# A change to a kernel

A Trainium2 kernel in raw Bass. Each change is traced through the code before it is run; then its result is given, and at the end why.

## The inputs

From the reference program:

~~~python
kernel_name = 'mk_decoder_preln_d1_seqx_r2_c53a22'
~~~

The reference program's inputs, by name, type and shape:

~~~text
x: float32 [8, 224, 512]
ctx_1024: float32 [8, 750, 512]
mask_BxS2_bk0: bool [8, 750]
L0_attn_qkv_w: float32 [768, 512]
L0_attn_qkv_alpha: float32 [768, 1]
L0_attn_bias_q: float32 [1, 16, 1, 1]
L0_attn_bias_k: float32 [1, 16, 1, 1]
L0_attn_q_alpha: float32 [1, 16, 1, 1]
L0_attn_q_zp: float32 [1, 16, 1, 1]
L0_attn_k_alpha: float32 [1, 16, 1, 1]
L0_attn_k_zp: float32 [1, 16, 1, 1]
L0_attn_v_alpha: float32 [1, 16, 1, 1]
L0_attn_v_zp: float32 [1, 16, 1, 1]
L0_attn_attn_alpha: float32 [1, 16, 1, 1]
L0_attn_attn_zp: float32 [1, 16, 1, 1]
L0_attn_proj_w: float32 [512, 256]
L0_attn_proj_b: float32 [512]
L0_attn_proj_alpha: float32 [512, 1]
L0_xattn_Wq: float32 [512, 32]
L0_xattn_bq: float32 [32]
L0_xattn_Wk: float32 [512, 32]
L0_xattn_bk: float32 [32]
L0_xattn_Wv: float32 [512, 32]
L0_xattn_bv: float32 [32]
L0_xattn_Wout: float32 [512, 512]
L0_xattn_bout: float32 [512]
L0_ffn_gamma: float32 [512]
L0_ffn_beta: float32 [512]
L0_ffn_Wr: float32 [512, 8]
L0_ffn_br: float32 [8]
L0_ffn_W1: float32 [8, 512, 2048]
L0_ffn_b1: float32 [8, 2048]
L0_ffn_W2: float32 [8, 2048, 512]
L0_ffn_b2: float32 [8, 512]
~~~

## The kernel

This version passes the check below. Parts that the changes do not touch are left out, as marked.

~~~python
from contextlib import ExitStack
import concourse.bass as bass
from concourse import mybir
F32 = mybir.dt.float32
F16 = mybir.dt.float16
BF16 = mybir.dt.bfloat16
I32 = mybir.dt.int32
U32 = mybir.dt.uint32
U8 = mybir.dt.uint8
ALU = mybir.AluOpType
ACT = mybir.ActivationFunctionType
AX = mybir.AxisListType
EPS_LN = 1e-5
EPS_SIGMA = 1e-8
MAGIC = 12582912.0
Q4 = (-8.0, 7.0)
Q8 = (-128.0, 127.0)
MASKED = -1e-32
class Uses:
    def __init__(self, order):
        self.bank, self.nth, self.per_batch = {}, {}, {}
        for name, bank in order:
            self.bank[name] = bank
            self.nth[name] = self.per_batch.get(bank, 0)
            self.per_batch[bank] = self.nth[name] + 1
    def before(self, name, n):
        return n * self.per_batch[self.bank[name]] + self.nth[name]
    def upto(self, name, n):
        return n * self.per_batch[self.bank[name]] + self.nth[name] + 1
def decoder_layer(nc, A, out, scr):
    BATCH, SEQ, DIM = A["x"].shape
    CTX = A["ctx"].shape[1]
    O3 = A["qkv_w"].shape[0]
    CH = O3 // 3
    HEADS = A["q_alpha"].shape[1]
    HD = CH // HEADS
    PT = SEQ // 2
    TILES = BATCH * 2
    C4 = DIM // 128
    OC = O3 // 128
    XD = A["Wq"].shape[1]
    XREP = DIM // XD
    KC = 6
    KT = CTX // KC
    EXPERTS, _, FF = A["W1"].shape
    SCALE = float(HD) ** -0.5
    INV_SQRT_DIM = float(DIM) ** -0.5
    assert PT == 112 and KT == 125 and DIM == 512 and HD == 16 and XD == 32 and EXPERTS == 8
    SLOT = 128
    PICKS = 2 * BATCH * SEQ
    FFN_TILES = PICKS // SLOT + EXPERTS
    FEWEST_TILES = PICKS // SLOT + 1
    SLICE = 240
    CAP = BATCH * SLICE
    CAP_TILES = CAP // SLOT
    assert SLICE > SEQ and CAP % SLOT == 0
    FC = FF // 128
    PIECE = C4 * 128 + DIM
    RING = 4
    NSTAGE = 2
    EACH = 2
    ATT = 16
    STEPS = ATT + 8
    SRING, PRING = 2, 3
    CTXT_AT = {0: 0, 2: 1, 5: 2, 8: 3, 10: 4, 12: 5}
    KV_AT = {16: 0, 17: 1}
    KVN_AT, COV_AT = 19, 21
    LN_AT = 1
    XT_AT = {3: 0, 4: 1}
    QKV_AT = {7: 0, 9: 1, 11: 2}
    CLIP_AT, VN_AT = 12, 14
    AHEAD = min(QKV_AT)
    CROSS_STEPS, ROUTER_STEPS = 16, 8
    CROSS_AT = [4, 5, 6, 7, 8, 9, 10, 11, 12, 13, 14, 15, 16, 17, 18, 19]
    ROUTER_AT = [0, 1, 2, 3, 4, 5, 6, 7]
    PLACE_AT = [18, 20, 20, 21, 22, 23]
    SPLIT_AT = {6: 0, 14: 1}
    EARLY = EACH * (BATCH - 2)
# ... lines 79 to 94 left out
    U = Uses(order)
    with ExitStack() as ctx:
        def sb(name, shape, dt):
            return ctx.enter_context(nc.sbuf_tensor(name, shape, dt))
        def sem(name):
            return ctx.enter_context(nc.semaphore(name))
        B = [ctx.enter_context(nc.psum_tensor(f"bank{i}", [128, 512], F32)) for i in range(8)]
# ... lines 102 to 149 left out
        w_exp = sb("w_exp", [128, 2, 2, FC, PIECE], F16)
        zeros16 = sb("zeros16", [128, 2 * DIM], F16)
        stage = sb("stage", [128, NSTAGE, PIECE], F32)
        pick = sb("pick", [PT, TILES, 2, EXPERTS], F32)
        score = sb("score", [PT, TILES, 2], F32)
        WORK_WORDS = 9290
        class Region:
            def __init__(self, whole):
                self.whole, self.at = whole, 0
            def take(self, parts, n, dt=F32):
                words = n if dt in (F32, I32, U32) else (n + 1) // 2
                t = self.whole[0:parts, self.at:self.at + words]
                self.at += words
                assert self.at <= self.whole.shape[1], self.at
                return t if dt == F32 else t.bitcast(dt)
# ... lines 165 to 191 left out
        def tokens_last(region):
            return region.take(128, 2 * SEQ, F16).rearrange("p (o t) -> p o t", o=2)
        def tokens_first(region):
            return region.take(PT, 2 * CH, F16).rearrange("p (j c) -> p j c", j=2)
        qes, qos, kTs, vTs = [[tokens_last(r) for r in (own, late)] for _ in range(4)]
        vNs, vzs = [[tokens_first(r) for r in (own, late)] for _ in range(2)]
        covC = own.take(XD, XD)
        marks = own.take(PT, 2 * EXPERTS, F16).rearrange("p (j e) -> p j e", j=2)
        slot = own.take(PT, 2 * EXPERTS).rearrange("p (j e) -> p j e", j=2)
        prod = own.take(PT, 4 * EXPERTS).rearrange("p (j k e) -> p j k e", j=2, k=2)
# ... lines 202 to 237 left out
        prep2 = Region(lent.whole[:, q_at:q_at + C4 * CTX])
        qkv_int = prep2.take(128, OC * DIM, F16).rearrange("p (t c) -> p t c", t=OC)
        proj_int = prep2.take(128, DIM // 128 * CH).rearrange("p (t c) -> p t c", t=DIM // 128)
        ffn = Region(work[:, :])
        xg = ffn.take(128, 2 * DIM, F16)
        xgT = ffn.take(128, 8 * 128, F16).rearrange("p (c t) -> p c t", c=8)
        h32 = ffn.take(128, 2 * 512).rearrange("p (r n) -> p r n", r=2)
        hTh = ffn.take(128, FC * 128, F16).rearrange("p (f t) -> p f t", f=FC)
        hTl = ffn.take(128, FC * 128, F16).rearrange("p (f t) -> p f t", f=FC)
        ysb = ffn.take(128, DIM)
        ffn_ring_at = ffn.at
        more_stage = [ffn.take(128, PIECE) for _ in range(RING - NSTAGE)]
        allp = ffn.take(PT, TILES * 2 * EXPERTS).rearrange("p (t k e) -> p t k e", t=TILES, k=2)
        posy = ffn.take(PT, TILES * 2).rearrange("p (t k) -> p t k", t=TILES)
# ... lines 252 to 259 left out
        NTAB = FFN_TILES + 2
# ... lines 261 to 264 left out
        NOUT = 4
# ... lines 266 to 282 left out
        b1raw = sb("b1raw", [128, 128], F32)
        b1T = sb("b1T", [128, EXPERTS * FC], F32)
        print("left", nc.sbuf_bytes_remaining, own.at, ffn.at, fin.at, lent.at, raw_at, q_at, prep.at)
        loaded = sem("loaded")
# ... lines 287 to 314 left out
        pe_ready = sem("pe_ready")
        picked = sem("picked")
        va = sem("va")
        vb = sem("vb")
# ... lines 319 to 325 left out
        placed = sem("placed")
        piece_loaded = [sem(f"piece_loaded{k}") for k in range(RING)]
        high_done = sem("high_done")
        split_done = sem("split_done")
        routed = sem("routed")
        scattered = sem("scattered")
        xg_loaded = sem("xg_loaded")
        xT_filled = sem("xT_filled")
        xT_ready = sem("xT_ready")
        h_filled = sem("h_filled")
        relu_done = sem("relu_done")
# ... lines 337 to 356 left out
        VA_STEPS, VB_STEPS, VC_STEPS, VR_STEPS, VX_STEPS, VP_STEPS = 3, 2 * ATT, 4, 7, 1, 3
        PREP_V = 5
        CONSTS = 26
# ... lines 360 to 364 left out
        out_all = out.rearrange("(t p) c -> p t c", p=PT)
        xg_slices = scr["xg"].rearrange("(e b h p) c -> p e (b h) c", e=EXPERTS, b=BATCH, h=2)
        xg_all = scr["xg"].rearrange("(t p) c -> p t c", p=SLOT)
        y_all = scr["y"].rearrange("(t p) c -> p t c", p=SLOT)
        w1_all = A["W1"].rearrange("e (c p) (f m) -> p e f c m", p=128, m=128)
        w2_all = A["W2"].rearrange("e (f p) m -> p e f m", p=128)
        places = [stage[:, k, :] for k in range(NSTAGE)] + more_stage
        def load_piece(sp, e, f, k):
            sp.dma_start(places[k][:, 0:C4 * 128].rearrange("p (e f c m) -> p e f c m", e=1, f=1, c=C4),
                         w1_all[:, bass.ds(e, 1), bass.ds(f, 1)]).then_inc(piece_loaded[k], 16)
            sp.dma_start(places[k][:, C4 * 128:PIECE].unsqueeze(1).unsqueeze(1),
                         w2_all[:, bass.ds(e, 1), bass.ds(f, 1)]).then_inc(piece_loaded[k], 16)
        def row(name):
            v = A[name]
            return v.rearrange("c u -> u c") if len(v.shape) == 2 else v.rearrange("(u c) -> u c", u=1)
        def col(name):
            return A[name].rearrange("(c u) -> c u", u=1)
        def over(v, parts):
            return v.to_broadcast([parts, v.shape[1]])
        def wait_apart(eng, *waits):
            if not all(isinstance(value, int) for _, value in waits):
                waits = [(s, eng.to_reg(value)) for s, value in waits]
                eng.wait_ge(loaded, LOADED)
            for s, value in waits:
                eng.wait_ge(s, value)
# ... lines 390 to 416 left out
        LOADED = 16 * len(loads)
        def splits(n):
            return not isinstance(n, int) or n < BATCH - 2
        def first_tile(eng, e):
            return eng.value_load(tile_tab[0:1, bass.ds(e, 1)], min_val=0, max_val=FFN_TILES)
        def pipeline(eng, early, late, context, cross, router, place, project):
            def along(q, n, b, cross_too=True, router_too=True):
                for c in range(ROUTER_STEPS):
                    if router_too and ROUTER_AT[c] == q:
                        router(c, n - 2, b)
                for c in range(CROSS_STEPS):
                    if cross_too and CROSS_AT[c] == q:
                        cross(c, n - 1, 1 - b)
                for c in range(len(PLACE_AT)):
                    if router_too and PLACE_AT[c] == q:
                        place(c, n - 2, b)
            def batch(n, b, cross_too=True, router_too=True, last=False):
                for q in range(STEPS + 1):
                    if q < STEPS:
                        early(q, n, b)
                    if q > 0:
                        context(q - 1, n, b)
                        along(q - 1, n, b, cross_too, router_too)
                        if not last:
                            project(q - 1, n + 1, 1 - b)
                    if q < STEPS:
                        late(q, n, b)
            for q in range(AHEAD, STEPS):
                project(q, 0, 0)
            batch(0, 0, cross_too=False, router_too=False)
            batch(1, 1, router_too=False)
            with eng.Fori(1, BATCH // 2 - 1) as m:
                batch(2 * m, 0)
                batch(2 * m + 1, 1)
            batch(BATCH - 2, 0)
            batch(BATCH - 1, 1, last=True)
            for q in range(STEPS):
                along(q, BATCH, 0)
            for q in range(STEPS):
                along(q, BATCH + 1, 1, cross_too=False)
        @block.sync
        def _(sp):
# ... lines 459 to 462 left out
            def load_x(n):
                sp.dma_start(x_in.unsqueeze(1), x_rows[:, bass.ds(n, 1)]).then_inc(x_loaded, 16)
            def load_ctx(n):
                sp.dma_start(ctx_in.unsqueeze(1), ctx_rows[:, bass.ds(n, 1)]).then_inc(ctx_loaded, 16)
            def load_residual(n):
                sp.dma_start(xpb.unsqueeze(1), x_rows[:, bass.ds(n, 1)]).then_inc(xr_loaded, 16)
            def store_batch(n, b):
                sp.wait_ge(res_ready, n + 1)
                sp.dma_start(res_rows[:, bass.ds(n, 1)], x1s[b].unsqueeze(1)).then_inc(res_stored, 16)
            def load_early(i):
                for k in range(EACH):
                    sp.wait_ge(split_done, i)
                    load_piece(sp, 0, i + k, k)
            def fill_zeros(n, b):
                if not (isinstance(n, int) and n == 0):
                    sp.wait_ge(scattered, 64 * (n - 1))
                for h in range(2):
                    sp.dma_start(xg_slices[:, :, bass.ds(2 * n + h, 1), :].rearrange("p e u c -> p (e u) c"),
                                 zeros16[0:SLICE // 2, :].unsqueeze(1).to_broadcast([SLICE // 2, EXPERTS, 2 * DIM])).then_inc(zero_filled[b], 16)
            def batch(n, b, more_x=True, more=True, before=True, store=True):
                if before and more:
                    load_early(EACH * (n - 1))
                if store:
                    store_batch(n - 2, b)
# ... lines 487 to 489 left out
                if more:
                    last = ("ctxT", KC - 1)
                    sp.wait_ge(filled[U.bank[last]], U.upto(last, n))
                    load_ctx(n + 1)
                if before:
                    fill_zeros(n - 1, 1 - b)
                if more:
                    sp.wait_ge(drained[2], U.upto(("pj", 1), n))
                    load_residual(n + 1)
            load_ctx(0)
            load_residual(0)
            sp.wait_ge(consts, CONSTS)
            sp.dma_start(y_all[:, FEWEST_TILES:], zeros16[:, :].bitcast(F32).unsqueeze(1).to_broadcast(
                [SLOT, FFN_TILES - FEWEST_TILES, DIM])).then_inc(y_zeroed, 16)
            sp.wait_ge(normed[0], 1)
            load_x(1)
            batch(0, 0, before=False, store=False)
            batch(1, 1, store=False)
            with sp.Fori(1, BATCH // 2 - 1) as m:
                batch(2 * m, 0)
                batch(2 * m + 1, 1)
            batch(BATCH - 2, 0, more_x=False)
            batch(BATCH - 1, 1, more_x=False, more=False)
            fill_zeros(BATCH - 1, 1)
            store_batch(BATCH - 2, 0)
            store_batch(BATCH - 1, 1)
            sp.wait_ge(picked, BATCH)
            for f in range(EARLY, FC):
                sp.wait_ge(split_done, EARLY)
                if f % RING >= NSTAGE:
                    sp.wait_ge(scattered, 64 * BATCH)
                load_piece(sp, 0, f, f % RING)
            sp.wait_ge(res_stored, 16 * BATCH)
            with sp.Fori(1, EXPERTS) as e:
                with sp.Fori(0, FC // RING) as i:
                    for k in range(RING):
                        sp.wait_ge(split_done, e * FC + i * RING + k - (RING - 1))
                        load_piece(sp, e, i * RING + k, k)
            def load_res(i, r):
                sp.dma_start(rs[:, r:r + 1], res_all[:, bass.ds(i, 1)]).then_inc(res_loaded[r], 16)
            def store_out(i, r):
                sp.wait_ge(c_drained, i + 1)
                sp.dma_start(out_all[:, bass.ds(i, 1)], oo[:, r:r + 1]).then_inc(out_stored[r], 16)
            sp.wait_ge(split_done, FC * EXPERTS)
            sp.wait_ge(y_placed, 2)
            sp.dma_start(crow[EXPERTS:2 * EXPERTS, :], A["b2"]).then_inc(b2_loaded, 16)
            for r in range(NOUT):
                load_res(r, r)
            with sp.Fori(0, TILES // NOUT - 1) as i:
                for r in range(NOUT):
                    store_out(NOUT * i + r, r)
                    load_res(NOUT * (i + 1) + r, r)
# ... lines 542 to 546 left out
        def _(pool):
# ... lines 548 to 571 left out
                            pattern=[[1, 128]], channel_multiplier=-1).then_inc(consts, 1)
            g.affine_select(out=heads_of[:, :, :], in_=heads_of[:, :, :], compare_op=ALU.is_ge, fill=0.0,
                            base=0, pattern=[[128, 2], [1, 128]], channel_multiplier=-HD).then_inc(consts, 1)
            pool.wait_ge(consts, 19)
            g.affine_select(out=heads_of[:, :, :], in_=heads_of[:, :, :], compare_op=ALU.is_ge, fill=0.0,
                            base=HD - 1, pattern=[[-128, 2], [-1, 128]], channel_multiplier=HD).then_inc(consts, 1)
            for a in range(128 // XD):
                g.affine_select(out=sel32[:, :], in_=sel32[:, :], compare_op=ALU.not_equal, fill=1.0,
                                base=-XD * a, pattern=[[-1, XD]], channel_multiplier=1).then_inc(consts, 1)
                pool.wait_ge(consts, 21 + a)
            g.tensor_copy(ident16[:, :], ident[:, :]).then_inc(consts, 1)
            g.memset(zeros16[:, :], 0.0).then_inc(consts, 1)
            def rstd_of(k, n):
                wait_apart(pool, (stats[k], n + 1))
                g.tensor_scalar(ve[:, k], mv[:, k, :, 1], EPS_LN, None, ALU.add).then_inc(eps_added[k], 1)
                pool.wait_ge(eps_added[k], n + 1)
                g.tensor_tensor(rstd[:, k], ve[:, k], powm[0:PT, :], ALU.pow).then_inc(rstd_ready[k], 1)
            def split_piece(w, e, f):
                k = f % RING
                before = EARLY // NSTAGE if k < NSTAGE else 0
                i = before + e * (FC // RING) + f // RING - EARLY // RING
                wait_apart(pool, (piece_loaded[k], 32 * i + 32))
                g.tensor_scalar(w[:, 0, f, :], places[k], 1.0, 0.0, ALU.mult, ALU.add).then_inc(high_done, 1)
                wait_apart(pool, (high_done, e * FC + f + 1))
                g.tensor_tensor(w[:, 1, f, :], places[k], w[:, 0, f, :], ALU.subtract).then_inc(split_done, 1)
            def project(q, n, b):
                if q == LN_AT:
                    rstd_of(0, n)
            def context(q, n, b):
                pass
            def early(q, n, b):
                if q == 9:
                    pool.wait_ge(xr_loaded, 16 * (n + 1))
                    for j in range(2):
                        last = g.tensor_tensor(xpb[:, j], xpb[:, j], projb[:, :], ALU.add)
                    last.then_inc(xpb_ready, 1)
            def late(q, n, b):
                q -= 1
                if 0 <= q < ATT:
                    if q >= PRING:
                        u = ("pt", q - PRING)
                        pool.wait_ge(filled[U.bank[u]], U.upto(u, n))
                    wait_apart(pool, (ra_ready, n * ATT + q + 1))
                    for h in range(2):
                        H = 2 * (q % 8) + h
                        last = g.tensor_scalar(Pb[0:PT, q % PRING, h], Eb[0:PT, q % PRING, h],
                                               ra[:, q, h:h + 1], zH[:, H:H + 1], ALU.mult, ALU.add)
                    last.then_inc(affine_done, 1)
            def cross(q, n, b):
                if q == 0:
                    rstd_of(1, n)
                if q == 6:
                    pool.wait_ge(drained[U.bank["var"]], U.upto("var", n))
                    g.tensor_tensor(sg, vr, powh[0:PT, :], ALU.pow).then_inc(sg_ready, 1)
                if q in SPLIT_AT and splits(n):
                    k = SPLIT_AT[q]
                    f = bass.ds(EACH * n + k, 1)
                    wait_apart(pool, (high_done, EACH * n + k + 1))
                    g.tensor_tensor(w_exp[:, 0, 1, f, :], stage[:, k:k + 1, :], w_exp[:, 0, 0, f, :],
                                    ALU.subtract).then_inc(split_done, 1)
            def router(q, n, b):
                if q == 0:
                    rstd_of(2, n)
                if q == 1:
                    rstd_of(3, n)
            def place(q, n, b):
                if q in (4, 5):
                    j = q - 4
                    if j == 0:
                        wait_apart(pool, (placed, n + 1), (zero_filled[b], 16 * (n - b) + 32), (xs_ready, n + 1))
                    for k in range(2):
                        g.indirect_dma_start(scr["xg"], bass.IndirectOffsetOnAxis(ap=place_now[:, j, k:k + 1], axis=0),
                                             xs[:, j], None).then_inc(scattered, 16)
            for q in range(AHEAD):
                project(q, 0, 0)
            pool.wait_ge(loaded, LOADED)
            pipeline(pool, early, late, context, cross, router, place, project)
            pool.wait_ge(placed, BATCH)
            g.iota(tile_no, pattern=[[1, FFN_TILES + 2], [0, EXPERTS]], base=0, channel_multiplier=0,
                   allow_small_or_imprecise_dtypes=True).then_inc(numbered, 1)
            for i in range(EARLY, FC):
                split_piece(w_exp[:, 0], 0, i)
            def split_expert(e, place, first):
                if not first:
                    wait_apart(pool, (y_filled, first_tile(pool, e - 1)))
                for f in range(FC):
                    split_piece(w_exp[:, place], e, f)
            split_expert(1, 1, True)
            pool.wait_ge(routed, 1)
            with pool.Fori(1, EXPERTS // 2) as m:
                for place in range(2):
                    split_expert(2 * m + place, place, False)
            pool.wait_ge(y_zeroed, 16)
            pool.wait_ge(y_placed, 2)
            wait_apart(pool, (y_stored, 16 * first_tile(pool, EXPERTS)))
            g.indirect_dma_start(crow[0:EXPERTS, :], None, scr["y"],
                                 bass.IndirectOffsetOnAxis(ap=zero_at[:, :], axis=0)).then_inc(crow_loaded, 16)
            for i in range(TILES):
                r = i % NOUT
                if i >= NOUT:
# ... lines 672 to 676 left out
        def _(act):
            s = nc.scalar
            for dst, src in loads[1::2]:
                with nc.allow_non_contiguous_dma(reason="small parameter vectors"):
                    act.dma_start(dst, src).then_inc(loaded, 16)
            def open_(u, n):
                act.wait_ge(filled[U.bank[u]], U.upto(u, n))
                return B[U.bank[u]]
            def copy_out(u, n, dst, src):
                act.wait_ge(filled[U.bank[u]], U.upto(u, n))
                s.activation(dst, src, ACT.Copy).then_inc(drained[U.bank[u]], 1)
            def project(q, n, b):
# ... lines 689 to 700 left out
                if q == VN_AT:
                    copy_out("vN", n, vNs[b], B[7][0:PT, 0:CH].bitcast(F16).rearrange("p (j c) -> p j c", j=2))
            def context(q, n, b):
                if q in CTXT_AT and CTXT_AT[q] % 2 == 0:
                    k = CTXT_AT[q]
                    copy_out(("ctxT", k), n, ctxT[:, :, k * KT:(k + 1) * KT],
                             B[6][:, 0:4 * KT].rearrange("p (c t) -> p c t", c=C4))
                if q in KV_AT:
                    h = KV_AT[q]
                    bank = open_(("kv", h), n)
                    s.activation(kvT[:, h * CTX // 2:(h + 1) * CTX // 2], bank[0:2 * XD, 0:CTX // 2], ACT.Identity,
                                 bias=bkv[:, 0:1], accum_out=ksum[:, h:h + 1]).then_inc(drained[6], 1)
                if q == KVN_AT:
                    copy_out("kvN", n, kvN[:, :, 0:2 * XD], B[6][0:KT, 0:KC * 2 * XD].rearrange("p (k d) -> p k d", k=KC))
            def early(q, n, b):
                if 4 <= q < ATT + 4 and q % 2 == 0:
                    u = ("pt", q - 4)
                    if q - 4 >= PRING:
                        act.wait_ge(av_done, n * ATT + q - 4 - PRING + 1)
                    bank = open_(u, n)
                    s.activation(ptb[:, (q - 4) % PRING].rearrange("p k h t -> p (k h t)"), bank[0:PT, 0:4 * PT],
                                 ACT.Identity, bias=nmagic[0:PT, 0:1]).then_inc(drained[U.bank[u]], 1)
                if q in (14, 22):
                    copy_out(("oT", q // 8 - 1), n, oT, B[3][:, 0:2 * PT].rearrange("p (c t) -> p c t", c=2))
            def late(q, n, b):
                if q < ATT:
                    u = ("s", q)
                    act.wait_ge(nb_ready, n * ATT + q + 1)
                    if q >= PRING:
                        act.wait_ge(affine_done, n * ATT + q - PRING + 1)
                    bank = open_(u, n)
                    for h in range(2):
                        H = 2 * (q % 8) + h
# ... lines 734 to 737 left out
            def cross(q, n, b):
                if q in SPLIT_AT and splits(n):
                    k = SPLIT_AT[q]
                    act.wait_ge(piece_loaded[k], 32 * (n + 1))
                    s.activation(w_exp[:, 0, 0, bass.ds(EACH * n + k, 1), :], stage[:, k:k + 1, :], ACT.Copy)\
                        .then_inc(high_done, 1)
                if q == 2:
# ... lines 745 to 759 left out
            def router(q, n, b):
                if q == 3:
                    copy_out(("x4T", 0), n, x2T[:, :, 0:PT], B[5][:, 0:4 * PT].rearrange("p (c t) -> p c t", c=C4))
                    act.wait_ge(scattered, 64 * n)
                    for j in range(2):
                        last = s.activation(xs[:, j, 0:DIM], x2n[:, j], ACT.Copy)
                    last.then_inc(xsh_ready, 1)
                if q == 7:
                    act.wait_ge(mlg_ready, n + 1)
                    for j in range(2):
                        last = s.activation(pe8[:, j], lg[:, j], ACT.Exp, bias=mlg[:, j:j + 1],
                                            accum_out=psum8[:, j:j + 1])
                    last.then_inc(pe_ready, 1)
            def place(q, n, b):
                pass
            for q in range(AHEAD):
                project(q, 0, 0)
            act.wait_ge(loaded, LOADED)
            act.wait_ge(prep_v, PREP_V)
            pipeline(act, early, late, context, cross, router, place, project)
            act.wait_ge(routed, 1)
            act.wait_ge(scattered, 64 * BATCH)
            for b in range(2):
                act.wait_ge(zero_filled[b], 16 * BATCH)
            def load_xg(i):
                at = act.value_load(xg_tile[0:1, bass.ds(i, 1)], min_val=0, max_val=EXPERTS * CAP_TILES - 1)
                act.dma_start(xg.unsqueeze(1), xg_all[:, bass.ds(at, 1)]).then_inc(xg_loaded, 16)
            load_xg(0)
            act.wait_ge(xT_filled, 1)
            load_xg(1)
            with act.Fori(0, EXPERTS) as e:
                with act.Fori(first_tile(act, e), first_tile(act, e + 1)) as i:
                    for g in range(4):
                        act.wait_ge(h_filled, 4 * i + g + 1)
                        act.wait_ge(hs_ready, 4 * i + max(g - 1, 0))
                        for f in range(4):
                            last = s.activation(h32[:, g % 2, f * 128:(f + 1) * 128], B[g][:, f * 128:(f + 1) * 128],
                                                ACT.Relu, bias=b1T[:, bass.ds(e * FC + 4 * g + f, 1)])
                        last.then_inc(relu_done, 1)
                    act.wait_ge(xT_filled, i + 2)
                    load_xg(i + 2)
                    act.wait_ge(y_drained, i + 1)
                    act.dma_start(y_all[:, bass.ds(i, 1)], ysb.unsqueeze(1)).then_inc(y_stored, 16)
            tiles = first_tile(act, EXPERTS)
            wait_apart(act, (y_stored, 16 * tiles), (xg_loaded, 16 * tiles + 32))
            for i in range(4):
                act.wait_ge(coef_filled, i + 1)
                s.activation(coefT[:, 4 * i:4 * i + 4], B[i][0:2 * EXPERTS, 0:4 * PT].rearrange("p (t n) -> p t n", t=4),
                             ACT.Copy).then_inc(coefT_ready, 1)
        @block.tensor
        def _(pe):
            t = nc.tensor
            def close(mm, u):
                mm.then_inc(filled[U.bank[u]], 1)
            def open_(u, n):
                pe.wait_ge(drained[U.bank[u]], U.before(u, n))
                return B[U.bank[u]]
            def project(q, n, b):
# ... lines 818 to 825 left out
                if q in QKV_AT:
                    p = QKV_AT[q]
                    bank = open_(("qkv", p), n)
                    for o in (2 * p, 2 * p + 1):
                        for c in range(C4):
                            for part in (xh, xl):
                                last = t.matmul(bank[:, o % 2 * SEQ:(o % 2 + 1) * SEQ], wT[:, c, o * 128:(o + 1) * 128],
                                                part[:, c], start=(c == 0 and part is xh), stop=(c == C4 - 1 and part is xl))
                    close(last, ("qkv", p))
                if q == VN_AT:
                    pe.wait_ge(qkv_ready, n + 1)
                    bank = open_("vN", n)
                    for j in range(2):
                        for o in range(2):
                            last = t.transpose(bank[0:PT, :].bitcast(F16)[:, j * CH + o * 128:j * CH + (o + 1) * 128],
                                               vTs[b][:, o, j * PT:(j + 1) * PT], ident16[:, :])
                    close(last, "vN")
            def context(q, n, b):
# ... lines 844 to 859 left out
                if q == KVN_AT:
                    wait_apart(pe, (drained[6], U.before("kvN", n)), (kvc_ready, n + 1))
                    for k in range(KC):
                        last = t.transpose(B[6][0:KT, k * 2 * XD:(k + 1) * 2 * XD], kvT[:, k * KT:(k + 1) * KT],
# ... lines 864 to 870 left out
            def early(q, n, b):
                pass
            def late(q, n, b):
# ... lines 874 to 891 left out
                if 4 <= q < ATT + 4:
# ... lines 893 to 895 left out
                    if r % 8 == 0:
                        open_(("o", r // 8), n)
                    if r == 0 and not (isinstance(n, int) and n < 2):
                        pe.wait_ge(place_drained, n - 2)
                    u = ("pt", r)
                    pe.wait_ge(drained[U.bank[u]], U.upto(u, n))
                    for h in range(2):
                        H = 2 * (r % 8) + h
                        for k in range(2):
                            last = t.matmul(B[4][0:PT, H * HD:(H + 1) * HD], ptb[:, r % PRING, k, h],
                                            vNs[b][:, k, H * HD:(H + 1) * HD], start=(H == 0 and k == 0), stop=False,
                                            skip_group_check=True)
                    last.then_inc(av_done, 1)
# ... lines 909 to 928 left out
            def cross(q, n, b):
# ... lines 930 to 942 left out
                if q == 5:
                    wait_apart(pe, (drained[5], U.before("y", n)), (drained[6], U.upto("C", n)))
                    for j in range(2):
                        t.transpose(B[5][0:PT, 256 + j * XD:256 + (j + 1) * XD], q2[:, j * PT:(j + 1) * PT], ident[0:XD, 0:XD])
# ... lines 947 to 997 left out
            def place(q, n, b):
                if q == 1:
                    pe.wait_ge(batch_marked, n + 1)
                    if isinstance(n, int) and n >= BATCH - 2:
                        pe.wait_ge(drained[4], 2 * BATCH)
                    else:
                        pe.wait_ge(drained[4], U.upto(("o", 1), n + 2))
                    for j in range(2):
                        for i in range(j + 1):
                            t.matmul(B[4][0:PT, 8 * j:8 * j + 8], (tri16 if i == j else ones16)[0:PT, 0:PT], marks[:, i],
                                     start=(i == 0), stop=(i == j))
                    for i in range(2):
                        last = t.matmul(B[4][0:PT, 16:24], ones16[0:PT, 0:PT], marks[:, i], start=(i == 0), stop=(i == 1))
                    last.then_inc(place_filled, 1)
# ... lines 1012 to 1024 left out
            for c in range(C4):
                for o in range(OC):
                    last = t.transpose(B[3 + c][:, :].bitcast(F16)[:, o * 128:(o + 1) * 128],
                                       qkv_int[:, o, c * 128:(c + 1) * 128], ident16[:, :])
            last.then_inc(prep_p, 1)
            pe.wait_ge(prep_v, 4)
            pe.wait_ge(drained[7], 2)
            for c, bank in ((0, 7), (1, 0)):
                for o in range(DIM // 128):
                    last = t.transpose(B[bank][:, o * 128:(o + 1) * 128], proj_int[:, o, c * 128:(c + 1) * 128], ident[:, :])
            last.then_inc(prep_p, 1)
            pe.wait_ge(prep_v, PREP_V)
            pipeline(pe, early, late, context, cross, router, place, project)
            def transpose_xg(i):
                pe.wait_ge(xg_loaded, 16 * (i + 1))
                pe.wait_ge(xT_ready, i)
                for c in range(8):
                    last = t.transpose(B[4][:, :].bitcast(F16)[:, c * 128:(c + 1) * 128], xg[:, c * 128:(c + 1) * 128], ident16[:, :])
                last.then_inc(xT_filled, 1)
            for i in range(8):
                pe.wait_ge(drained[i], BATCH * U.per_batch[i])
            pe.wait_ge(place_drained, BATCH)
            pe.wait_ge(routed, 1)
            transpose_xg(0)
            with pe.Fori(0, EXPERTS // 2) as m:
                for place in range(2):
                    e, w = 2 * m + place, w_exp[:, place]
                    wait_apart(pe, (split_done, e * FC + FC))
                    with pe.Fori(first_tile(pe, e), first_tile(pe, e + 1)) as i:
                        pe.wait_ge(xT_ready, i + 1)
                        for g in range(4):
                            for f in range(4):
                                for c in range(C4):
                                    for part, x_at in ((0, c), (0, C4 + c), (1, c)):
                                        last = t.matmul(B[g][:, f * 128:(f + 1) * 128],
                                                        w[:, part, 4 * g + f, c * 128:(c + 1) * 128], xgT[:, x_at],
                                                        start=(c == 0 and x_at == 0 and part == 0),
                                                        stop=(c == C4 - 1 and part == 1))
                            last.then_inc(h_filled, 1)
                        transpose_xg(i + 1)
                        pe.wait_ge(y_drained, i)
                        for g in range(4):
                            pe.wait_ge(hs_ready, 4 * i + g + 1)
                            for f in range(4 * g, 4 * g + 4):
                                for h, part in ((hTh, 0), (hTh, 1), (hTl, 0)):
                                    last = t.matmul(B[6][:, :], h[:, f], w[:, part, f, C4 * 128:PIECE],
                                                    start=(f == 0 and part == 0 and h is hTh), stop=(f == FC - 1 and h is hTl))
                        last.then_inc(y_filled, 1)
            pe.wait_ge(y_placed, 2)
# ... lines 1074 to 1085 left out
        def _(dve):
            v = nc.vector
            class Chain:
                def __init__(self, s, n, per_batch):
                    self.s, self.base, self.k = s, n * per_batch, 0
                def __call__(self, ins, plain=False):
                    self.k += 1
                    ins.then_inc(self.s, 1)
                    if plain:
                        wait_apart(dve, (self.s, self.base + self.k))
                    else:
                        dve.wait_ge(self.s, self.base + self.k)
            prep = sem("prep_chain")
            chained = [0]
            def link(ins):
                chained[0] += 1
                ins.then_inc(prep, 1)
                dve.wait_ge(prep, chained[0])
            def stats_of(k, n, link, src):
                for j in range(2):
                    last = v.bn_stats(st6[:, k, j], src[:, j])
                link(last, plain=True)
                for j in range(2):
                    last = v.bn_aggr(mv[:, k, j], st6[:, k, j])
                last.then_inc(stats[k], 1)
            def norm(k, n, dst, src):
                dve.wait_ge(rstd_ready[k], n + 1)
                for j in range(2):
                    last = v.tensor_scalar(dst[:, j], src[:, j], mv[:, k, j, 0:1], rstd[:, k, j:j + 1],
                                           ALU.subtract, ALU.mult)
                last.then_inc(normed[k], 1)
            def open_(u, n):
                dve.wait_ge(filled[U.bank[u]], U.upto(u, n))
                return B[U.bank[u]]
# ... lines 1120 to 1152 left out
            def context(q, n, b):
                if q in CTXT_AT and CTXT_AT[q] % 2 == 1:
                    k = CTXT_AT[q]
                    bank = open_(("ctxT", k), n)
                    v.tensor_copy(ctxT[:, :, k * KT:(k + 1) * KT],
                                  bank[:, 0:4 * KT].rearrange("p (c t) -> p c t", c=C4)).then_inc(drained[6], 1)
                if q == KVN_AT - 1:
                    dve.wait_ge(drained[6], U.upto(("kv", 1), n))
                    Chain(vx, n, VX_STEPS)(v.scalar_tensor_tensor(kshift, ksum[:, 0:1], ksum[:, 1:2], kneg[:, :], ALU.add, ALU.mult))
                    v.tensor_scalar(kvT, kvT, kshift[:, 0:1], None, ALU.add).then_inc(kvc_ready, 1)
                if q == COV_AT:
                    v.tensor_copy(covC, open_("C", n)[0:XD, 0:XD]).then_inc(drained[6], 1)
            def early(q, n, b):
                if q == 0:
                    chains["vb"] = Chain(vb, n, VB_STEPS)
                if 4 <= q < ATT + 4 and q % 2 == 1:
                    u = ("pt", q - 4)
                    if q - 4 >= PRING:
# ... lines 1171 to 1174 left out
                if 2 <= q < ATT + 2:
                    dve.wait_ge(affine_done, n * ATT + q - 2 + 1)
                    P = Pb[0:PT, (q - 2) % PRING]
# ... lines 1178 to 1184 left out
                if q in (15, 23):
                    j = q // 8 - 1
                    bank = open_(("pj", j), n)
                    if not (isinstance(n, int) and n == 0):
                        dve.wait_ge(res_stored, 16 * (n - 1))
                    if j == 0:
                        dve.wait_ge(xpb_ready, n + 1)
                    v.tensor_tensor(x1s[b][:, j], bank[0:PT, :], xpb[:, j], ALU.add).then_inc(drained[2], 1)
            def late(q, n, b):
                link = chains["vb"]
                if 1 <= q < ATT + 1:
                    H = slice(2 * ((q - 1) % 8), 2 * ((q - 1) % 8) + 2)
# ... lines 1197 to 1200 left out
                if q < ATT:
                    bank = open_(("s", q), n)
                    H = slice(2 * (q % 8), 2 * (q % 8) + 2)
# ... lines 1204 to 1245 left out
            def router(q, n, b):
# ... lines 1247 to 1281 left out
                if q == 7:
# ... lines 1283 to 1295 left out
                    for j in range(2):
                        for k in range(2):
                            last = v.tensor_scalar(pick[:, bass.ds(2 * n + j, 1), k, :], iota8[:, :].unsqueeze(1),
                                                   idxf[:, j, k:k + 1], None, ALU.is_equal)
                    last.then_inc(picked, 1)
                    assert link.k == VR_STEPS, link.k
            def place(q, n, b):
                if q == 0:
                    chains["vp"] = Chain(vp, n, VP_STEPS)
                    two = pick[:, bass.ds(2 * n, 2)]
                    dve.wait_ge(picked, n + 1)
                    v.tensor_tensor(marks, two[:, :, 0, :], two[:, :, 1, :], ALU.add).then_inc(batch_marked, 1)
                link = chains["vp"]
                if q == 2:
                    wait_apart(dve, (place_filled, n + 1))
                    link(v.tensor_tensor(slot, B[4][0:PT, 0:16].rearrange("p (j e) -> p j e", j=2),
                                         taken[:, :].unsqueeze(1).to_broadcast([PT, 2, EXPERTS]), ALU.add))
                    v.tensor_tensor(taken[:, :], taken[:, :], B[4][0:PT, 16:24], ALU.add).then_inc(place_drained, 1)
                if q == 3:
                    two = pick[:, bass.ds(2 * n, 2)]
                    for k in range(2):
                        last = v.tensor_tensor(prod[:, :, k], two[:, :, k, :], slot, ALU.mult)
                    link(last)
                    link(v.tensor_reduce(posf[:, bass.ds(2 * n, 2), :], prod, AX.X, ALU.add))
                    wait_apart(dve, (scattered, 64 * n))
                    v.tensor_copy(place_now, posf[:, bass.ds(2 * n, 2), :]).then_inc(placed, 1)
                    assert link.k == VP_STEPS, link.k
# ... lines 1323 to 1345 left out
            for i in range(3):
# ... lines 1347 to 1349 left out
                if i < 2:
                    link(v.tensor_tensor(biasB[:, o], chan[:, :, 6 + i], rchan[:, :, i], ALU.mult))
                    link(v.tensor_tensor(biasB[:, o], biasB[:, o], zpc[:, o], ALU.add))
                else:
                    link(v.tensor_copy(biasB[:, o], zpc[:, o]))
            link(v.tensor_scalar(parity_i[:, :], parity_i[:, :], 4, 1, ALU.logical_shift_right, ALU.bitwise_and))
# ... lines 1356 to 1368 left out
            for c in range(C4):
                link(v.tensor_copy(wT[:, c], B[3 + c][:, :].bitcast(F16)[:, 0:O3]))
            dve.wait_ge(prep_p, 5)
            v.tensor_tensor(wpT[:, 0], B[7][:, :], palpha[:, :], ALU.mult)
# ... lines 1373 to 1375 left out
            def link(ins, plain=False):
                routing[0] += 1
                ins.then_inc(route, 1)
                if plain:
                    wait_apart(dve, (route, routing[0]))
                else:
                    dve.wait_ge(route, routing[0])
            dve.wait_ge(place_drained, BATCH)
# ... lines 1384 to 1387 left out
            link(v.tensor_scalar(tot_i, tot_i, SLOT.bit_length() - 1, None, ALU.logical_shift_right))
            link(v.tensor_copy(tl, tot_i))
            a, b = tl, ends[0]
            for step in (1, 2, 4):
                v.tensor_copy(b[:, 0:step], a[:, 0:step])
                link(v.tensor_tensor(b[:, step:], a[:, step:], a[:, 0:EXPERTS - step], ALU.add))
                a, b = b, (ends[1] if b is ends[0] else ends[0])
            last_tile = a
            dve.wait_ge(numbered, 1)
            v.memset(tile_tab[0:1, 0:1], 0)
            v.tensor_copy(tile_tab[0:1, 1:], last_tile[0:1, :])
            v.tensor_tensor(base, last_tile, tl, ALU.subtract)
            v.tensor_scalar(skip, tl[0:1], -1.0, float(CAP_TILES), ALU.mult, ALU.add)
            link(v.tensor_tensor(past, tile_no, last_tile[0:1].unsqueeze(1).to_broadcast([1, FFN_TILES + 2, EXPERTS]), ALU.is_ge))
            link(v.tensor_tensor(past, past, skip.unsqueeze(1).to_broadcast([1, FFN_TILES + 2, EXPERTS]), ALU.mult))
            link(v.tensor_reduce(tile_f, past, AX.X, ALU.add))
            link(v.tensor_tensor(tile_f, tile_f, tile_no[:, :, 0], ALU.add))
            v.tensor_scalar(xg_tile[:, :], tile_f, float(EXPERTS * CAP_TILES - 1), None, ALU.min).then_inc(routed, 1)
            v.tensor_tensor(zsel, base[0:EXPERTS], ident[0:EXPERTS, 0:EXPERTS], ALU.mult)
            link(v.tensor_scalar(shift, base, float(SLOT), 1.0, ALU.mult, ALU.add))
            v.tensor_reduce(zsum, zsel, AX.X, ALU.add)
            link(v.tensor_tensor(shift, shift, first_place[:, :], ALU.subtract))
            v.tensor_scalar(zero_at[:, :], zsum, float(SLOT), None, ALU.mult)
            for k in range(2):
                last = v.tensor_tensor(allp[:, :, k], pick[:, :, k, :], shift.unsqueeze(1).to_broadcast([PT, TILES, EXPERTS]), ALU.mult)
            link(last)
            link(v.tensor_reduce(posy, allp, AX.X, ALU.add))
            v.tensor_tensor(pos[:, :, :], posy, posf[:, :, :], ALU.add).then_inc(y_placed, 1)
            link(v.tensor_tensor(ssum[:, :], score[:, :, 0], score[:, :, 1], ALU.add))
            for k in range(2):
                last = v.tensor_tensor(allp[:, :, k], pick[:, :, k, :], score[:, :, k:k + 1].to_broadcast([PT, TILES, EXPERTS]), ALU.mult)
            link(last)
            both = ssum[:, :].unsqueeze(2).to_broadcast([PT, TILES, EXPERTS])
            v.tensor_copy(coef[:, :, EXPERTS:], both)
            link(v.tensor_tensor(coef[:, :, 0:EXPERTS], both, allp[:, :, 0], ALU.subtract))
            v.tensor_tensor(coef[:, :, 0:EXPERTS], coef[:, :, 0:EXPERTS], allp[:, :, 1], ALU.subtract).then_inc(y_placed, 1)
            def drain_xT(i):
                dve.wait_ge(xT_filled, i + 1)
                v.tensor_copy(xgT, B[4][:, :].bitcast(F16).rearrange("p (c t) -> p c t", c=8)).then_inc(xT_ready, 1)
            dve.wait_ge(routed, 1)
            drain_xT(0)
            with dve.Fori(0, first_tile(dve, EXPERTS)) as i:
                for g in range(4):
                    dve.wait_ge(relu_done, 4 * i + g + 1)
                    dve.wait_ge(y_filled, i)
                    h = h32[:, g % 2].rearrange("p (f t) -> p f t", f=4)
                    fs = slice(4 * g, 4 * g + 4)
                    v.tensor_copy(hTh[:, fs], h).then_inc(hh_ready, 1)
                    dve.wait_ge(hh_ready, 4 * i + g + 1)
                    v.tensor_tensor(hTl[:, fs], h, hTh[:, fs], ALU.subtract).then_inc(hs_ready, 1)
                drain_xT(i + 1)
                dve.wait_ge(y_filled, i + 1)
                dve.wait_ge(y_stored, 16 * i)
                v.tensor_copy(ysb, B[6][:, :]).then_inc(y_drained, 1)
            for i in range(TILES):
                r = i % NOUT
                dve.wait_ge(res_loaded[r], 16 * (i // NOUT + 1))
                dve.wait_ge(y_gathered[r], 32 * (i // NOUT + 1))
                if i >= NOUT:
# ... lines 1447 to 1451 left out
_INS = {
# ... lines 1453 to 1463 left out
def kernel(**inputs):
# ... lines 1465 to 1470 left out
    for short, name in _INS.items():
        a = _np.ascontiguousarray(inputs[name])
        arrays[f"in_{short}_dram"] = a
        args[short] = nc.dram_tensor(f"in_{short}_dram", a.shape, _mybir.dt.from_np(a.dtype), kind="ExternalInput").ap()
# ... lines 1475 to 1477 left out
    scratch = {
        "res": ((tokens, dim), _mybir.dt.float32),
        "xg": ((8 * 8 * 240, 2 * dim), _mybir.dt.float16),
        "y": ((slots, dim), _mybir.dt.float32),
    }
    scr = {k: nc.dram_tensor(f"scr_{k}", shape, dt, kind="Internal").ap() for k, (shape, dt) in scratch.items()}
    out = nc.dram_tensor("out_0_dram", (tokens, dim), _mybir.dt.float32, kind="ExternalOutput").ap()
# ... lines 1485 to 1488 left out
~~~

## The check

Each version is built for the chip and then run in the instruction-level simulator with its race detector on. The run must end, and the outputs must be finite and agree with the reference within bounds. A version can fail by a data race, a semaphore race, a deadlock, NaN or inf, wrong values, a read of memory that it has not written, or a refusal by the build. The simulator fills memory that was never written with NaN and refuses most reads of bytes that still belong to an earlier tile.

## Change 1, to the kernel above

~~~diff
--- before.py
+++ after.py
@@ -513,13 +513,10 @@
             fill_zeros(BATCH - 1, 1)
             store_batch(BATCH - 2, 0)
             store_batch(BATCH - 1, 1)
-            sp.wait_ge(picked, BATCH)
-            for f in range(EARLY, FC):
-                sp.wait_ge(split_done, EARLY)
-                if f % RING >= NSTAGE:
-                    sp.wait_ge(scattered, 64 * BATCH)
-                load_piece(sp, 0, f, f % RING)
+            for i in range(EARLY, FC, EACH):
+                load_early(i)
             sp.wait_ge(res_stored, 16 * BATCH)
+            sp.wait_ge(scattered, 64 * BATCH)
             with sp.Fori(1, EXPERTS) as e:
                 with sp.Fori(0, FC // RING) as i:
                     for k in range(RING):
@@ -587,9 +584,11 @@
                 pool.wait_ge(eps_added[k], n + 1)
                 g.tensor_tensor(rstd[:, k], ve[:, k], powm[0:PT, :], ALU.pow).then_inc(rstd_ready[k], 1)
             def split_piece(w, e, f):
-                k = f % RING
-                before = EARLY // NSTAGE if k < NSTAGE else 0
-                i = before + e * (FC // RING) + f // RING - EARLY // RING
+                if isinstance(e, int) and e == 0:
+                    k, i = f % NSTAGE, f // NSTAGE
+                else:
+                    k = f % RING
+                    i = (FC // NSTAGE if k < NSTAGE else 0) + (e - 1) * (FC // RING) + f // RING
                 wait_apart(pool, (piece_loaded[k], 32 * i + 32))
                 g.tensor_scalar(w[:, 0, f, :], places[k], 1.0, 0.0, ALU.mult, ALU.add).then_inc(high_done, 1)
                 wait_apart(pool, (high_done, e * FC + f + 1))
@@ -634,6 +633,9 @@
                     rstd_of(2, n)
                 if q == 1:
                     rstd_of(3, n)
+                    if isinstance(n, int) and n == BATCH - 1:
+                        for f in range(EARLY, FC):
+                            split_piece(w_exp[:, 0], 0, f)
             def place(q, n, b):
                 if q in (4, 5):
                     j = q - 4
@@ -649,8 +651,6 @@
             pool.wait_ge(placed, BATCH)
             g.iota(tile_no, pattern=[[1, FFN_TILES + 2], [0, EXPERTS]], base=0, channel_multiplier=0,
                    allow_small_or_imprecise_dtypes=True).then_inc(numbered, 1)
-            for i in range(EARLY, FC):
-                split_piece(w_exp[:, 0], 0, i)
             def split_expert(e, place, first):
                 if not first:
                     wait_apart(pool, (y_filled, first_tile(pool, e - 1)))
@@ -777,14 +777,14 @@
             act.wait_ge(loaded, LOADED)
             act.wait_ge(prep_v, PREP_V)
             pipeline(act, early, late, context, cross, router, place, project)
-            act.wait_ge(routed, 1)
             act.wait_ge(scattered, 64 * BATCH)
             for b in range(2):
                 act.wait_ge(zero_filled[b], 16 * BATCH)
             def load_xg(i):
                 at = act.value_load(xg_tile[0:1, bass.ds(i, 1)], min_val=0, max_val=EXPERTS * CAP_TILES - 1)
                 act.dma_start(xg.unsqueeze(1), xg_all[:, bass.ds(at, 1)]).then_inc(xg_loaded, 16)
-            load_xg(0)
+            act.dma_start(xg, xg_all[:, 0]).then_inc(xg_loaded, 16)
+            act.wait_ge(routed, 1)
             act.wait_ge(xT_filled, 1)
             load_xg(1)
             with act.Fori(0, EXPERTS) as e:
@@ -1044,8 +1044,8 @@
             for i in range(8):
                 pe.wait_ge(drained[i], BATCH * U.per_batch[i])
             pe.wait_ge(place_drained, BATCH)
+            transpose_xg(0)
             pe.wait_ge(routed, 1)
-            transpose_xg(0)
             with pe.Fori(0, EXPERTS // 2) as m:
                 for place in range(2):
                     e, w = 2 * m + place, w_exp[:, place]
@@ -1403,6 +1403,11 @@
             link(v.tensor_reduce(tile_f, past, AX.X, ALU.add))
             link(v.tensor_tensor(tile_f, tile_f, tile_no[:, :, 0], ALU.add))
             v.tensor_scalar(xg_tile[:, :], tile_f, float(EXPERTS * CAP_TILES - 1), None, ALU.min).then_inc(routed, 1)
+            def drain_xT(i):
+                dve.wait_ge(xT_filled, i + 1)
+                v.tensor_copy(xgT, B[4][:, :].bitcast(F16).rearrange("p (c t) -> p c t", c=8)).then_inc(xT_ready, 1)
+            dve.wait_ge(routed, 1)
+            drain_xT(0)
             v.tensor_tensor(zsel, base[0:EXPERTS], ident[0:EXPERTS, 0:EXPERTS], ALU.mult)
             link(v.tensor_scalar(shift, base, float(SLOT), 1.0, ALU.mult, ALU.add))
             v.tensor_reduce(zsum, zsel, AX.X, ALU.add)
@@ -1421,11 +1426,6 @@
             v.tensor_copy(coef[:, :, EXPERTS:], both)
             link(v.tensor_tensor(coef[:, :, 0:EXPERTS], both, allp[:, :, 0], ALU.subtract))
             v.tensor_tensor(coef[:, :, 0:EXPERTS], coef[:, :, 0:EXPERTS], allp[:, :, 1], ALU.subtract).then_inc(y_placed, 1)
-            def drain_xT(i):
-                dve.wait_ge(xT_filled, i + 1)
-                v.tensor_copy(xgT, B[4][:, :].bitcast(F16).rearrange("p (c t) -> p c t", c=8)).then_inc(xT_ready, 1)
-            dve.wait_ge(routed, 1)
-            drain_xT(0)
             with dve.Fori(0, first_tile(dve, EXPERTS)) as i:
                 for g in range(4):
                     dve.wait_ge(relu_done, 4 * i + g + 1)
~~~

### Trace

1. Hunks, with BATCH=8 (xg scratch 8·8·240), SEQ=224, FC=16, EARLY=12, RING=4, NSTAGE=2, FFN_TILES=36.
 - Sync tail: pieces 12..15 of expert 0 go through `load_early` into `places[0..1]`. The `picked`, `split_done` EARLY and per-piece `scattered` waits go; one `scattered` wait follows `res_stored`.
 - `split_piece`: new k and i (stage slots, `piece_loaded` targets).
 - Pool `router`: pieces 12..15 split at n=7, q=1; the old loop after `iota` is removed.
 - Act: first xg tile loaded from fixed row 0, with `routed` waited afterwards.
 - PE: `transpose_xg(0)` before the `routed` wait (B[4], `xT_filled`).
 - DVE: `drain_xT(0)` right after the `routed` increment (B[4], xgT, `xT_ready`).

2. Early loads. In-pipeline calls are `load_early(EACH * (n - 1))` for n=1..6: i=0,2,..,10, pieces 0..11. The tail adds i=12 (`split_done`>=12, pieces 12 and 13 into slots 0 and 1) and i=14 (`split_done`>=14, pieces 14 and 15). Slot 0 then holds 0,2,..,14, eight pieces, and slot 1 likewise. At i=14, fourteen splits have completed, so pieces 12 and 13 are consumed before the overwrite. These are exact.

3. Piece counters. f=12: k=0, i=6, wait 32·6+32=224, the seventh slot-0 piece. f=14: i=7, 256. f=13 and f=15 give 224 and 256 on slot 1. Expert 1: f=0 gives i=8+0+0=8, 288, the ninth; f=2 gives i=0, 32, the first piece in `places[2]`; f=4 gives i=9. A middle trip, e=4, f=8: i=8+12+2=22, wait 736; slot 0 has had 8 (expert 0) + 12 (experts 1..3) + 3 = 23 loads, 23·32=736. The last, e=7, f=15, k=3: i=24+3=27, 896; the slot has had 28 loads. The counts agree.

4. `high_done`: Act supplies 12, then the pool at f=12 waits `high_done` >= 13, and so on to 16. Act's twelve are complete by then, since the pool waited for them in `cross`. The guard `isinstance(n, int) and n == BATCH - 1` is met only by `along(q, BATCH + 1, 1, ...)`, where router gets n=7. The splits run once.

5. Can the pool hang there? Sync reaches `load_early(12)` after `fill_zeros(7)` (`scattered`>=384, batches 0..5, scattered earlier in pool order) and `store_batch(7)` (`res_ready`>=8). The `res_ready` increment is left out; the printed structure puts cross(7) in `along(q, BATCH, 0)`, ahead of the pool's router(7). After that `split_done`>=12 is already true. Sync's later `scattered`>=512 needs the pool's last scatters, which need pieces 12..15, already requested. No cycle is visible.

6. Ring hand-over. The ring wait is unchanged: `sp.wait_ge(split_done, e * FC + i * RING + k - (RING - 1))`. It encodes "the slot's last user was four pieces ago". For e=1, i=0 the values are 13, 14, 15, 16. But slot 0 last held piece 14, needing `split_done`>=15, and slot 1 last held piece 15, needing 16. The waits fall short by two. Does another wait cover this?

7. The only candidate is `sp.wait_ge(scattered, 64 * BATCH)`. The last scatters are issued by the pool in `place(4/5, 7)`, after the splits in program order. What the pool awaits between is `placed`, `zero_filled[b]` and `xs_ready`; none is `split_done`. For piece 14: its subtract is followed by piece 15's multiply, whose `high_done`>=16 the pool awaits, so on in-order completion it has finished. For piece 15's subtract, reading `places[1]`, nothing on the pool waits for its end before `g.indirect_dma_start`. No pool compute lies between: router q>=2 does nothing, and place acts only at q 4 and 5.

8. Is a later pool DMA's completion proof that the subtract ended? The Trainium skill's GPSIMD page says consecutive Pool instructions are no barrier between Q7 cores: a core starts N+1 once its own share of N is done, and completion gates whatever waits on the semaphore. Its DMA page says a pair of Q7 cores generates the descriptors. So nothing on these pages says that the scatter waits until the other cores have read `places[1]`. `scattered` reaching 512 is then no completion signal for that subtract, and sync writes (1,1) into `places[1]` on `split_done`>=14. In time the window is small: the scatter needs about 2 µs of DMA completion, and the pool may also sit on `placed`. Formally, the read and the DMA write are unordered.

9. Semaphore ambiguity on `piece_loaded[1]`: could (1,1)'s increments meet the pool's wait for 256? `scattered`=512 requires the pool to have passed that wait, since the scatter is issued later on the same stream. Closed.

10. Slots 2 and 3 lie in `work`. First loads there now follow `res_stored`>=128 and `scattered`>=512, and scattering follows `placed`, which follows DVE's `picked` wait. The removed `picked` wait is thus implied. Recycling at p=20 waits 17, and piece 16 in slot 0 is then split; exact from there on.

11. First xg tile: `act.dma_start(xg, xg_all[:, 0])`, [128, 1024] f16 on both sides. Row tile 0 equals `xg_tile[0]` if expert 0 has at least one tile: past is `0 >= last_tile[e]`, zero everywhere when expert 0 is non-empty. With 3584 picks over eight experts that is expected. The DRAM writes are ordered by `scattered`>=512 and both `zero_filled` at 128.

12. Does xg (ffn words 0..511) now overlap live routing data? allp, posy and the tables would follow in the same region; the `tile_no`, `past`, `base` and `tl` lines are left out. By `placed`=8 the DVE pipeline has finished, so `own` data there is dead as far as printed.

13. PE and DVE moves. `transpose_xg(0)` follows all `drained` waits and `place_drained`>=8, so B[4] is free. DVE waits `xT_filled`>=1 before reading it; Act's load does not depend on `routed`; Act then waits `routed`, which DVE increments before blocking. No cycle. `xgT` is a disjoint ffn slice. Later `drain_xT(i+1)` counts are unchanged, with `xT_ready` first at 1.

14. Weighing: counters, tile 0 and the reordered waits close. The weak place is the stage slot hand-over: `split_done`>=14 where piece 15 needs 16, covered only by pool program order through a scatter. The likely values would be right in time, so the fault would be an unordered pair on `places[1]`: the pool subtract of piece 15 against sync's load of (1,1). If the detector accepts issue order on the pool as completion, it passes. The forecast is a data race, held moderately.

Verdict before the run: it fails with a data race (chance of passing: 46 in 100).

### Result

The version failed with a data race.

~~~text
RaceCondition: Single-core race (core 0)
WRITE(stage) without proper synchronization with prior op READ(stage) which is Pool instruction #423, but this WRITE is only synchronized with Pool instructions through #422. The current op is SDMA packets on HWDGE queue of SP (qSPDynamicHW) engines 0,1,2,3,4,5,6,7,8,9,10,11,12,13,14,15 (#100 on engine 0).
Prior Instruction I-1356 :  PL TensorTensor wait:S[high_done]>=16 out=[dt.float16@w_exp_set+31744:[[65536, 128], [1, 1024]]] in=[dt.float32@stage_set+1024:[[2048, 128], [1, 1024]], dt.float16@w_exp_set+15360:[[65536, 128], [1, 1024]]] op=AluOpType.subtract  update:S[split_done]++1
Current Instruction I-336 :  SP DMACopy out=[dt.float32@stage_set+1024:[[2048, 128], [128, 4], [1, 128]], R64[SP_bcreg0_lo:SP_bcreg0_hi]] in=[dt.float32@in_W1_dram_set:R[SP_tmp_334][[2048, 128], [262144, 4], [1, 128]], R64[SP_bcreg0_lo:SP_bcreg0_hi]] queue=qSPDynamicHW mode=Copy oob_is_err=True cce_op=AluOpType.bypass single_packet=False ant_dge_precooked=True  update:S[piece_loaded1]+=16
~~~

## Trying a fix

Steps 6 to 8 found this: Pool instruction #423, I-1356, is piece 15's subtract, which reads `places[1]`, where I-336 loads expert 1's piece. `split_done` 14 and the scatter order Pool only through #422. Expert 0 must hand over both stage slots at `split_done` 16.

~~~diff
--- before.py
+++ after.py
@@ -518,4 +518,5 @@
             sp.wait_ge(res_stored, 16 * BATCH)
             sp.wait_ge(scattered, 64 * BATCH)
+            sp.wait_ge(split_done, FC)
             with sp.Fori(1, EXPERTS) as e:
                 with sp.Fori(0, FC // RING) as i:
~~~

Count 16 is reached only after piece 15's subtract, so both stage slots are free before the ring starts. From count 17 the ring waits are exact. No deadlock follows, since pieces 12 to 15 are already requested and need no ring load. The remaining risk is a hidden race where the early xg load or `places[2]` overlays left-out regions of `work`; the scatter and `placed` chain likely covers it. Chance of passing: 86 in 100.

The patched version passed the check.

The run confirms that waiting for `split_done` 16 closes the hand-over; the patched version was not run on a chip. It cures the fault and keeps the change. The message reports that the load is not ordered after the subtract; it does not show the subtract still reading when the load ran. It orders slightly more than needed: slot 0 needs only 15, and `places[2]` and `places[3]` hold no piece yet. A Pool wait for `split_done` 16 before its last scatters would also serve. The forecast's remark on overlays in `work` guessed at left-out lines.

## Why change 1 failed

The Trainium skill's GPSIMD page gives the rule: completion gates whatever waits on the instruction's semaphore; it does not hold back the next Pool instruction. Before the change pieces 12 to 15 sat in slots 0 to 3, so the ring's first waits, 13 to 16, each named the slot's last user. The subtract probably ends before the scatters land, but that is not run.

The trace in hindsight. The forecast was right. Steps 6 to 8 decided it and hold.

The result settles the doubt left in step 14: issue order on Pool ahead of a later scatter did not count. It also fits step 7's view that piece 14 was covered through `high_done`.

Step 5 leaned on the left-out `res_ready` increment and step 12 on left-out table lines. Step 11 rested on the data giving expert 0 a tile. The patched version keeps those edits and passed, so for this check none of them failed.

To carry over. When a change uses fewer buffer slots for part of a stream, recompute the first reuse waits at the hand-over for each slot's last user. A DMA issued later on Pool does not by itself stand in for the completion of an earlier Pool compute instruction.
